# A change to a kernel

A Trainium2 kernel in raw Bass. Each change is traced through the code before it is run; then its result is given, and at the end why.

## The inputs

The reference program's inputs, by name, type and shape:

~~~text
x: float32 [50000, 128]
src: int32 [25000]
dst: int32 [25000]
edge_type_200: int32 [25000]
L0_gnn_rel_embed: float32 [200, 128]
L0_gnn_W_r1: float32 [128, 128]
L0_gnn_W_sl1: float32 [128, 128]
L0_gnn_W_el1: float32 [128, 128]
L0_gnn_W_r2: float32 [128, 128]
L0_gnn_W_sl2: float32 [128, 128]
L0_gnn_W_el2: float32 [128, 128]
L1_gnn_Wq: float32 [128, 128]
L1_gnn_bq: float32 [128]
L1_gnn_Wk: float32 [128, 128]
L1_gnn_bk: float32 [128]
L1_gnn_Wv: float32 [128, 128]
L1_gnn_bv: float32 [128]
L1_gnn_Wo: float32 [128, 128]
L1_gnn_bo: float32 [128]
L1_gnn_g1: float32 [128]
L1_gnn_b1: float32 [128]
L1_gnn_g2: float32 [128]
L1_gnn_b2: float32 [128]
L1_gnn_W1: float32 [128, 512]
L1_gnn_bf1: float32 [512]
L1_gnn_W2: float32 [512, 128]
L1_gnn_bf2: float32 [128]
~~~

## The kernel

This version passes the check below. Parts that the changes do not touch are left out, as marked.

~~~python
from contextlib import ExitStack
import concourse.bass as bass
from concourse import mybir
F32 = mybir.dt.float32
# ... lines 5 to 10 stand in the diff
P = 128
D = 128
HEADS, HD = 8, 16
FFN = 512
FCH = FFN // P
# ... lines 16 to 19 left out
GUN = 16
# ... lines 21 to 28 stand in the diff
    def ago(self, lag, total=None):
# ... lines 30 to 48 left out
        self.before = [0] * len(self)
# ... lines 50 to 54 left out
def wait(eng, sem, value):
    if not isinstance(value, int) or value > 0:
        eng.wait_ge(sem, value)
def heads(ap):
    return ap.rearrange("p (h d) -> p h d", h=HEADS)
def gnn_program(nc, x, src, dst, edge_type_200, L0_gnn_rel_embed, L0_gnn_W_r1, L0_gnn_W_sl1, L0_gnn_W_el1,
# ... lines 61 to 65 left out
    GE = -(-E // GROUP)
    T = GE * GT
    Q = T // 2
# ... lines 69 to 75 stand in the diff
        return n * GROUP if not isinstance(n, int) else min(n * GROUP, N - GROUP)
    EDGES = GE * GROUP
# ... lines 78 to 86 left out
    root = ExitStack()
    with root:
# ... lines 89 to 92 left out
        def sb(name, shape, dt=F32, ctx=root):
            return ctx.enter_context(nc.sbuf_tensor(named(name), shape, dt))
        def ps(name, ctx):
            return ctx.enter_context(nc.psum_tensor(named(name), [P, 512], F32))
        in_use = []
        def sem(name, ctx):
            in_use.append(ctx.enter_context(nc.semaphore(named(name))))
            return in_use[-1]
# ... lines 101 to 111 left out
            return ctx.enter_context(nc.Block())
# ... lines 113 to 118 stand in the diff
            eng.sem_inc(passed[{nc.sync: "sync", nc.gpsimd: "gpsimd", nc.vector: "vector"}[eng]], 1)
# ... lines 120 to 124 left out
        def edge_row(g, first, last):
            return edge_rows[2 * g:2 * g + 2, first * W:last * W].partition_broadcast(P)
        def tile_row(rows, j, kind):
            at = kind * W + (j % 2) * P
            return rows[:, j // 2, at:at + P]
# ... lines 130 to 137 stand in the diff
        w_vqk = sb("w_vqk", [D, 3 * D])
# ... lines 139 to 143 left out
        w_1 = sb("w_1", [D, FFN])
# ... lines 145 to 155 stand in the diff
        done_t = sb("done_t", [Q, W])
# ... lines 157 to 160 left out
        after = sb("after", [Q, Q])
        before = sb("before", [Q, Q])
        first_last = sb("first_last", [Q, 2 * Q])
        dst_fl = sb("dst_fl", [Q, 2])
        def prepare():
            with ExitStack() as c:
                src_i = sb("src_i", [Q, W], I32, c)
                dst_i = sb("dst_i", [Q, W], I32, c)
                type_i = sb("type_i", [Q, W], I32, c)
                row_id = sb("row_id", [Q, 1], I32, c)
                odd = sb("odd", [Q, 1], I32, c)
                prev_i = sb("prev_i", [Q, P], I32, c)
# ... lines 173 to 179 stand in the diff
                seg_f = sb("seg_f", [Q, W], F32, c)
                norm_f = sb("norm_f", [Q, W], F32, c)
# ... lines 182 to 184 left out
                rows = sb("rows", [Q, KINDS, W], U8, c)
# ... lines 186 to 197 left out
                vecs = sb("vecs", [P, 3], F32, c)
                bv_cols = sb("bv_cols", [P, P], F32, c)
                p_row = ps("p_row", c)
                p_cnt = ps("p_cnt", c)
                p_col = [ps(f"p_col{s}", c) for s in range(3)]
                p_vqk = ps("p_vqk", c)
                p_att = ps("p_att", c)
                p_bf1 = ps("p_bf1", c)
                filled = sem("filled", c)
                loaded = sem("loaded", c)
                edges_in = sem("edges_in", c)
                weights_in = sem("weights_in", c)
                consts = sem("consts", c)
# ... lines 211 to 222 left out
                turned = sem("turned", c)
# ... lines 224 to 229 left out
                def _(e):
                    e.memset(src_i[:], 0).then_inc(filled, 1)
                    e.memset(dst_i[:], N).then_inc(filled, 1)
                    e.memset(type_i[:], 0).then_inc(filled, 1)
# ... lines 234 to 240 stand in the diff
                    e.memset(head_sum[:], 1.0).then_inc(consts, 1)
# ... lines 242 to 249 stand in the diff
                    e.affine_select(out=up[:], in_=up[:], compare_op=ALU.is_gt, fill=0.0, base=0,
                                    pattern=[[1, Q]], channel_multiplier=-1).then_inc(consts, 1)
                    e.affine_select(out=down[:], in_=down[:], compare_op=ALU.is_gt, fill=0.0, base=0,
# ... lines 253 to 264 stand in the diff
                    by_row = dst[0:FULL * W].rearrange("(q i) -> q i", i=W)
                    e.dma_start(side_i[1:Q, 0:1], by_row[:, W - 1:W], allow_slow_non_contiguous=True).then_inc(edges_in, 16)
# ... lines 267 to 274 stand in the diff
                    e.wait_ge(src_ready, 1)
# ... lines 276 to 282 stand in the diff
                    for n, a in enumerate((L1_gnn_Wv, L1_gnn_Wq, L1_gnn_Wk)):
# ... lines 284 to 293 left out
                    e.dma_start(bf1[:], L1_gnn_bf1.rearrange("(c p) -> p c", p=P), allow_slow_non_contiguous=True).then_inc(loaded, 16)
                    e.wait_ge(deg_ready, 1)
# ... lines 296 to 302 stand in the diff
                    mm.then_inc(row_ready, 1)
# ... lines 304 to 313 stand in the diff
                    e.matmul(p_cnt[0:Q, 1:2], after[:], behind[:, 0:1], start=True, stop=True).then_inc(cnt_ready, 1)
# ... lines 315 to 318 left out
                    for ch in range(FCH):
                        mm = e.matmul(p_bf1[:, ch:ch + 1], w_1[:, ch * P:(ch + 1) * P], gcol[:, 3:4], start=True, stop=True)
                    mm.then_inc(bf1_ready, 1)
# ... lines 322 to 328 stand in the diff
                    def chain(ins):
                        made[0] += 1
# ... lines 331 to 341 stand in the diff
                    e.tensor_copy(dst_fl[:, 1:2], dst_f[:, W - 1:W])
                    e.tensor_copy(sides[:, 0, 0:1], side[:, 0:1])
# ... lines 344 to 358 stand in the diff
                    e.memset(same_next[:, W - 1:W], 0.0)
                    e.tensor_tensor(same_prev[:, 1:W], dst_f[:, 1:W], dst_f[:, 0:W - 1], ALU.is_equal)
# ... lines 361 to 401 left out
# ... lines 402 to 412 stand in the diff
                    e.tensor_scalar(bv_cols[:], ones[:, 0:P], bias_vqk[:, 0:1], None, ALU.mult).then_inc(bv_ready, 1)
                    e.wait_ge(bf1_ready, 1)
                    e.tensor_tensor(bf1[:], bf1[:], p_bf1[:, 0:FCH], ALU.add)
                    e.tensor_scalar(w_vqk[:], w_vqk[:], gcol[:, 0:1], None, ALU.mult)
# ... lines 417 to 426 stand in the diff
                x_dst = sb("x_dst", [P, PN, 2, D], F32, c)
                xT = sb("xT", [P, 2, GROUP], F32, c)
# ... lines 429 to 434 left out
                mv = sb("mv", [P, 4, GT, 2], F32, c)
                std = sb("std", [P, 2, GT], F32, c)
# ... lines 437 to 443 stand in the diff
                below = sb("below", [P, T], F32, c)
                base = sb("base", [P, T], F32, c)
# ... lines 446 to 465 left out
                std_ready = sem("std_ready", c)
                rstd_ready = sem("rstd_ready", c)
                shift_ready = sem("shift_ready", c)
                x1_ready = sem("x1_ready", c)
                x1_rest_ready = sem("x1_rest_ready", c)
# ... lines 471 to 474 left out
                below_ready = sem("below_ready", c)
# ... lines 476 to 480 left out
                def rows(table, g):
                    at = group_rows(g)
                    return table[at:at + GROUP]
                def at_step(n, lag):
                    return 0 <= n - lag < NG
                def search_step(n, lag):
                    return n >= lag and (n - lag) % 2 == 0 and (n - lag) // 2 < GE
                @block.gpsimd
                def _(e):
                    for m in range(NG):
                        wait(e, dst_stored[m % PN], 16 * (m // PN))
                        for j in range(2):
# ... lines 493 to 498 stand in the diff
                        if at_step(n, A + 5):
                            g = n - A - 5
                            if g == NG - 1:
# ... lines 502 to 509 stand in the diff
                            e.wait_ge(x1_rest_ready, g + 1)
                            e.dma_start(rows(both_table[:, X1, :], g).rearrange("(p a) d -> p a d", a=GT), x_in[:, g % XN, :, :])\
# ... lines 512 to 534 left out
                def _(e):
                    def pick(k, half):
                        e.wait_ge(at_least_ready, k + 1)
# ... lines 538 to 545 stand in the diff
# ... lines 546 to 549 left out
                        if at_step(n, A + 3):
# ... lines 551 to 553 left out
                            for a in range(GT):
# ... lines 555 to 564 stand in the diff
# ... lines 565 to 567 left out
                        if at_step(n, A):
# ... lines 569 to 571 left out
# ... lines 572 to 577 stand in the diff
                        e.wait_ge(picked, 2 * k + half + 1)
                        if k == 0:
                            e.wait_ge(upper_ready, 1)
                        for j in range(2):
                            t = k * GT + 2 * half + j
                            ins = e.activation(junk[:, 0, :], p_s[half][:, j * (P + 1):j * (P + 1) + P], ACT.Sign, scale=-1.0,
                                               bias=upper[:, t:t + 1], accum_out=signs[:, t:t + 1])
                            ins.then_inc(signs_ready, 1)
                            e.wait_ge(signs_ready, t + 1)
                    for n in range(STEPS):
                        if at_step(n, A + 1):
# ... lines 589 to 591 left out
                            e.activation(xT[:, g % 2, :], p_x[:], ACT.Copy).then_inc(xT_ready, 1)
# ... lines 593 to 602 left out
                        if at_step(n, A + 3):
# ... lines 604 to 606 left out
                            e.activation(low2[:, g % 2, :], p_2[g % 2][:], ACT.Copy, scale=SLOPE).then_inc(low2_ready, 1)
                        if search_step(n, A + 2):
# ... lines 609 to 616 stand in the diff
                                ins = e.activation(row, row, ACT.Identity, scale=rstd[:, g % 2, a:a + 1], bias=shift[:, g % 2, a:a + 1])
                            ins.then_inc(x1_ready, 1)
                        if at_step(n, A + 6):
                            g = n - A - 6
                            e.wait_ge(mv_ready, g + 1)
                            wait(e, rstd_ready, g - 1)
                            e.activation(std[:, g % 2, :], mv[:, g % 4, :, 1], ACT.Sqrt, bias=eps[:]).then_inc(std_ready, 1)
                @block.vector
                def _(e):
                    def count_below(k, half):
                        e.wait_ge(signs_ready, k * GT + 2 * half + 2)
                        wait(e, below_ready, 2 * k + half)
                        pair = p_s[half][:, 0:2 * (P + 1)].rearrange("p (j i) -> p j i", j=2)
                        t = k * GT + 2 * half
                        e.tensor_copy(base[:, t:t + 2], pair[:, :, P])
                        for j in range(2):
                            ins = e.tensor_scalar(junk[:, 1, :], pair[:, j, 0:P], src_col[:, t + j:t + j + 1], None, ALU.is_lt, ALU.add,
                                                  accum_out=below[:, t + j:t + j + 1])
                            ins.then_inc(place_done, 1)
                            e.wait_ge(place_done, t + j + 1)
# ... lines 637 to 648 stand in the diff
                            wait(e, sum_ready, g - 1)
# ... lines 650 to 658 stand in the diff
                            wait(e, mv_ready, g - 1)
# ... lines 660 to 665 stand in the diff
                            e.tensor_tensor(x_in[:, g % XN, :, :].rearrange("p a d -> p (a d)"), h2[:, g % 2, :],
                                            x_in[:, g % XN, :, :].rearrange("p a d -> p (a d)"), ALU.add).then_inc(sum_ready, 1)
                        if at_step(n, A + 5):
                            g = n - A - 5
                            e.wait_ge(stats_ready, g + 1)
                            wait(e, x1_rest_ready, g - 3)
# ... lines 672 to 675 left out
                        if at_step(n, A + 7):
                            g = n - A - 7
                            for a in range(ON_ACT, GT):
# ... lines 679 to 688 stand in the diff
# ... lines 689 to 700 left out
                    def chain(ins):
                        made[0] += 1
                        ins.then_inc(place_done, 1)
                        e.wait_ge(place_done, made[0])
# ... lines 705 to 719 left out
# ... lines 720 to 730 stand in the diff
                ownT = sb("ownT", [P, 2, GROUP], F32, c)
# ... lines 732 to 734 left out
                mv = sb("mv", [P, 4, GT, 2], F32, c)
# ... lines 736 to 742 stand in the diff
                rows_in = sems("rows_in", RN, c)
                own_in = sems("own_in", HN, c)
# ... lines 745 to 753 stand in the diff
# ... lines 754 to 762 left out
                std_ready = sem("std_ready", c)
                rstd_ready = sem("rstd_ready", c)
                shift_ready = sem("shift_ready", c)
# ... lines 766 to 768 left out
# ... lines 769 to 781 stand in the diff
# ... lines 782 to 788 left out
                        if at_step(n, 0):
# ... lines 790 to 797 stand in the diff
                                    .then_inc(own_in[g % HN], 16)
                            else:
                                e.dma_start(h_own[:, g % HN, :, :], edges_of(h1_table, g)).then_inc(own_in[g % HN], 16)
                                wait(e, sum_ready, g - HN + 1)
                                e.dma_start(x_dst[:, g % HN, :, :].rearrange("p j d -> p (j d)"), group_of(edge_x, g))\
                                    .then_inc(dst_in[g % HN], 16)
# ... lines 804 to 817 left out
                def _(e):
                    for n in range(STEPS):
                        if at_step(n, A + 2):
# ... lines 821 to 827 left out
                            for j in range(GT):
# ... lines 829 to 831 left out
                                else:
# ... lines 833 to 848 stand in the diff
# ... lines 849 to 863 left out
                def _(e):
                    for n in range(STEPS):
                        if at_step(n, A + 2):
                            g = n - A - 2
# ... lines 868 to 878 stand in the diff
# ... lines 879 to 882 left out
                        if l and at_step(n, A + 6):
# ... lines 884 to 886 left out
                            e.activation(std[:, g % 2, :], mv[:, g % 4, :, 1], ACT.Sqrt, bias=eps[:]).then_inc(std_ready, 1)
                        if at_step(n, A + 3):
# ... lines 889 to 891 left out
# ... lines 892 to 897 stand in the diff
                            e.wait_ge(std_ready, g + 1)
                            wait(e, row_ready, g - 1)
                            e.reciprocal(rstd[:, g % 2, :], std[:, g % 2, :]).then_inc(rstd_ready, 1)
# ... lines 901 to 907 stand in the diff
# ... lines 908 to 940 left out
                        for j in range(GT):
# ... lines 942 to 955 left out
                            if at_step(n, A + 1):
                                g = n - A - 1
                                t = g * GT + j
                                if j == 0:
                                    e.wait_ge(rows_in[g % RN], 16 * (g // RN + 1))
                                    wait(e, acc_prod, g - 1)
                                ins = e.tensor_scalar(mate[:, g % 2, j * P:(j + 1) * P], row_of(g, j, SEG), seg_col[:, t:t + 1],
# ... lines 963 to 977 stand in the diff
            with ExitStack() as c:
                rows = sb("rows", [P, SN, 2, W], U8, c)
# ... lines 980 to 983 left out
                mv = sb("mv", [P, 3, 2 * GT, 2], F32, c)
                std = sb("std", [P, 2, 2 * GT], F32, c)
                rstd = sb("rstd", [P, 2, 2 * GT], F32, c)
                shift = sb("shift", [P, 2, 2 * GT], F32, c)
# ... lines 988 to 994 left out
                rows_in = sems("rows_in", SN, c)
                dst_in = sems("dst_in", SN, c)
# ... lines 997 to 999 left out
                std_ready = sem("std_ready", c)
                rstd_ready = sem("rstd_ready", c)
                kept_ready = sem("kept_ready", c)
                shift_ready = sem("shift_ready", c)
# ... lines 1004 to 1025 left out
                def at_step(n, lag):
                    return 0 <= n - lag < GE
# ... lines 1028 to 1224 left out
                both = sb("both", [Q, HEADS, W], F32, c)
# ... lines 1226 to 1240 left out
                turned = sem("turned", c)
# ... lines 1242 to 1307 left out
                    def chain(ins):
                        made[0] += 1
                        ins.then_inc(dve_done, 1)
                        e.wait_ge(dve_done, made[0])
# ... lines 1312 to 1364 left out
        def weighted(values, alpha):
            RN, VN = 6, 9
            with ExitStack() as c:
                rows = sb("rows", [P, RN, 2, 2 * W], U8, c)
# ... lines 1369 to 1377 left out
                rows_in = sems("rows_in", RN, c)
# ... lines 1379 to 1391 left out
                def at_step(n, lag):
                    return 0 <= n - lag < GE
# ... lines 1394 to 1490 left out
        def ffn():
            with ExitStack() as c:
# ... lines 1493 to 1499 left out
                mv = sb("mv", [P, GUN, GT, 2], F32, c)
                var = sb("var", [P, 2, GT], F32, c)
                rstd = sb("rstd", [P, 2, GT], F32, c)
# ... lines 1503 to 1517 left out
                rstd_ready = sem("rstd_ready", c)
# ... lines 1519 to 1642 left out
                def _(e):
# ... lines 1644 to 1648 left out
                    def step(t):
# ... lines 1650 to 1687 left out
                        if (g := t.ago(13)):
                            e.wait_ge(rstd2_ready, g.n + 1)
# ... lines 1690 to 1698 stand in the diff
            logits = sb("logits", [P, T, 2 * HEADS], F32, att)
# ... lines 1700 to 1723 left out
~~~

## The check

Each version is built for the chip and then run in the instruction-level simulator with its race detector on. The run must end, and the outputs must be finite and agree with the reference within bounds. A version can fail by a data race, a semaphore race, a deadlock, NaN or inf, wrong values, a read of memory that it has not written, or a refusal by the build. The simulator fills memory that was never written with NaN and refuses most reads of bytes that still belong to an earlier tile. The race detector takes semaphore waits and drains, with what follows from them, as order. Queue order serves between TensorE's matmuls and transposes, except in the row-tile case below; on another engine it does not order a compute instruction's write after an earlier compute instruction's read, whatever the distance. It also counts as data races, when nothing orders them, two engines on one PSUM bank and 32-partition quadrant, reads included; two matmuls from different row tiles of one tiling mode into one bank and quadrant; and two Pool instructions in which different Q7 cores both read or both write the same 16 partitions, the cores being counted from each operand's start partition. A wait on an engine's compute instruction covers its earlier compute instructions. Most reads of SBUF or PSUM bytes last written under another tensor's name are refused, padding included.

## Change 1, to the kernel above

~~~diff
--- before.py
+++ after.py
@@ -5,6 +5,7 @@
 I32 = mybir.dt.int32
 U8 = mybir.dt.uint8
 U16 = mybir.dt.uint16
+BF16 = mybir.dt.bfloat16
 ALU = mybir.AluOpType
 ACT = mybir.ActivationFunctionType
 AX_X = mybir.AxisListType.X
@@ -21,8 +22,9 @@
 GT = 4
 GROUP = GT * P
 W = 2 * P
-TYPE, SEG, FROM_PREV, TO_NEXT = range(4)
-KINDS = 4
+SEG, FROM_PREV, TO_NEXT = range(3)
+KINDS = 3
+BYTE = 256
 class Turn:
     def __init__(self, n, k, b, total, unroll):
         self.n, self.k, self.b, self.total, self.unroll = n, k, b, total, unroll
@@ -69,7 +71,6 @@
     FULL = E // W
     REST = E - FULL * W
     assert FULL == Q - 1 and 0 < REST
-    RELS = L0_gnn_rel_embed.shape[0]
     NG = -(-N // GROUP)
     assert NG == Q
     def group_rows(n):
@@ -113,6 +114,7 @@
         def sems(name, n, ctx):
             return [sem(f"{name}{k}", ctx) for k in range(n)]
         gathered, scattered = (DmaSems([sem(f"{name}{k}", root) for k in range(10)]) for name in ("gathered", "scattered"))
+        types_in = sem("types_in", root)
         passed = {engine: sem(f"passed_{engine}", root) for engine in ("sync", "gpsimd", "vector")}
         in_use.clear()
         def gate(eng):
@@ -130,8 +132,6 @@
         ident = sb("ident", [P, P])
         eps = sb("eps", [P, 1])
         minus_half = sb("minus_half", [P, GT])
-        rel_id = sb("rel_id", [P, 2])
-        rel = sb("rel", [P, 2, D])
         w_r = [sb(f"w_r{l}", [D, D]) for l in range(2)]
         w_sl = [sb(f"w_sl{l}", [D, D]) for l in range(2)]
         w_el = [sb(f"w_el{l}", [D, D]) for l in range(2)]
@@ -145,11 +145,11 @@
         w_2 = sb("w_2", [P, FCH, D])
         bf1 = sb("bf1", [P, FCH])
         bf2 = sb("bf2", [P, 1])
-        idx = sb("idx", [P, 5, T], I32)
-        SRC, DST, AT_END, H_SRC, X_SRC = range(5)
+        idx = sb("idx", [P, 6, T], I32)
+        SRC, DST, AT_END, H_SRC, X_SRC, TYPE = range(6)
         src_col = sb("src_col", [P, T])
         first_col = sb("first_col", [Q, 2])
-        tile_step = sb("tile_step", [Q, 2, P + 1])
+        tile_step = sb("tile_step", [Q, 2, 2, P + 1], BF16)
         seg_col = sb("seg_col", [P, T])
         norm_col = sb("norm_col", [P, T])
         done_col = sb("done_col", [P, T])
@@ -173,7 +173,12 @@
                 prev_f = sb("prev_f", [Q, P], F32, c)
                 src_out = sb("src_out", [Q, W], U16, c)
                 side_i = sb("side_i", [Q, 2], I32, c)
+                step_f = sb("step_f", [Q, 2, P + 1], F32, c)
+                step_i = sb("step_i", [Q, 2, P + 1], I32, c)
+                low_i = sb("low_i", [Q, 2, P + 1], I32, c)
+                low_f = sb("low_f", [Q, 2, P + 1], F32, c)
                 src_f = sb("src_f", [Q, W], F32, c)
+                type_f = sb("type_f", [Q, W], F32, c)
                 dst_f = sb("dst_f", [Q, W], F32, c)
                 dst_in = sb("dst_in", [Q, W], F32, c)
                 end_f = sb("end_f", [Q, W], F32, c)
@@ -234,7 +239,6 @@
                     e.memset(side_i[:], -1).then_inc(filled, 1)
                     e.memset(prev_i[:], 0).then_inc(filled, 1)
                     e.iota(row_id[:], pattern=[[1, 1]], base=0, channel_multiplier=1).then_inc(filled, 1)
-                    e.memset(rel[:], 0.0).then_inc(filled, 1)
                     e.memset(ident[:], 0.0).then_inc(consts, 1)
                     e.memset(up[:], 1.0).then_inc(consts, 1)
                     e.memset(down[:], 1.0).then_inc(consts, 1)
@@ -242,8 +246,6 @@
                     e.memset(ones[:], 1.0).then_inc(consts, 1)
                     e.memset(eps[:], EPS).then_inc(consts, 1)
                     e.memset(minus_half[:], -0.5).then_inc(consts, 1)
-                    e.iota(rel_id[:], pattern=[[P, 2]], base=0, channel_multiplier=1,
-                           allow_small_or_imprecise_dtypes=True).then_inc(consts, 1)
                     e.wait_ge(consts, 4)
                     e.affine_select(out=ident[:], in_=ident[:], compare_op=ALU.not_equal, fill=1.0, base=0,
                                     pattern=[[-1, P]], channel_multiplier=1).then_inc(consts, 1)
@@ -253,12 +255,12 @@
                                     pattern=[[-1, Q]], channel_multiplier=1).then_inc(consts, 1)
                     e.affine_select(out=head_sum[:], in_=head_sum[:], compare_op=ALU.is_ge, fill=0.0, base=0,
                                     pattern=[[-HD, HEADS]], channel_multiplier=1).then_inc(consts, 1)
-                    e.wait_ge(consts, 12)
+                    e.wait_ge(consts, 11)
                     e.affine_select(out=head_sum[:], in_=head_sum[:], compare_op=ALU.is_ge, fill=0.0, base=HD - 1,
                                     pattern=[[HD, HEADS]], channel_multiplier=-1).then_inc(consts, 1)
                 @block.sync
                 def _(e):
-                    e.wait_ge(filled, 7)
+                    e.wait_ge(filled, 6)
                     for t, a in ((dst_i, dst), (src_i, src), (type_i, edge_type_200)):
                         e.dma_start(t[0:FULL, :], a[0:FULL * W].rearrange("(q i) -> q i", i=W)).then_inc(edges_in, 16)
                         e.dma_start(t[FULL:Q, 0:REST], a[FULL * W:E].rearrange("(q i) -> q i", i=REST)).then_inc(edges_in, 16)
@@ -267,8 +269,6 @@
                     e.dma_start(side_i[0:FULL - 1, 1:2], by_row[1:FULL, 0:1], allow_slow_non_contiguous=True).then_inc(edges_in, 16)
                     e.dma_start(side_i[FULL - 1:FULL, 1:2], dst[FULL * W:FULL * W + 1].rearrange("(q i) -> q i", i=1)).then_inc(edges_in, 16)
                     e.dma_start(prev_i[1:Q, :], dst[P:P + FULL * W].rearrange("(q i) -> q i", i=W)[:, 0:P]).then_inc(edges_in, 16)
-                    e.dma_start(rel[:, 0, :], L0_gnn_rel_embed[0:P, :]).then_inc(weights_in, 16)
-                    e.dma_start(rel[0:RELS - P, 1, :], L0_gnn_rel_embed[P:RELS, :]).then_inc(weights_in, 16)
                     for t, a in ((w_r[0], L0_gnn_W_r1), (w_sl[0], L0_gnn_W_sl1), (w_el[0], L0_gnn_W_el1),
                                  (w_r[1], L0_gnn_W_r2), (w_sl[1], L0_gnn_W_sl2), (w_el[1], L0_gnn_W_el2)):
                         e.dma_start(t[:], a).then_inc(weights_in, 16)
@@ -276,7 +276,7 @@
                     e.dma_start(edge_src, src_out[:]).then_inc(rows_out, 16)
                     e.wait_ge(rows_ready, 1)
                     e.dma_start(edge_rows, rows[:].rearrange("q k i -> q (k i)")).then_inc(rows_out, 16)
-                    e.wait_ge(weights_in, 8 * 16)
+                    e.wait_ge(weights_in, 6 * 16)
                     e.wait_ge(rows_out, 32)
                 @block.scalar
                 def _(e):
@@ -296,7 +296,7 @@
                     e.activation(norm_f[:], tmp[:], ACT.Sqrt).then_inc(root_ready, 1)
                 @block.tensor
                 def _(e):
-                    e.wait_ge(consts, 13)
+                    e.wait_ge(consts, 12)
                     e.wait_ge(diag_ready, 2)
                     for s in range(2):
                         mm = e.matmul(p_row[0:Q, s * Q:(s + 1) * Q], ones[0:Q, 0:Q], diag[:, s, :], start=True, stop=True)
@@ -304,10 +304,10 @@
                     def to_columns(n, t):
                         for s in range(2):
                             at = (n % 2) * T + s * Q
-                            mm = e.transpose(p_col[n // 2][:, at:at + Q], t[:, s * P:(s + 1) * P], ident[0:Q, 0:Q])
+                            mm = e.transpose((*p_col, p_row)[n // 2][:, at:at + Q], t[:, s * P:(s + 1) * P], ident[0:Q, 0:Q])
                         mm.then_inc(turned, 1)
                     e.wait_ge(cols_ready, 1)
-                    for n, t in enumerate((src_f, dst_in, end_f, seg_f, done_t)):
+                    for n, t in enumerate((src_f, dst_in, end_f, seg_f, done_t, type_f)):
                         to_columns(n, t)
                     e.wait_ge(masks_ready, 1)
                     e.matmul(p_cnt[0:Q, 0:1], before[:], ahead[:, W - 1:W], start=True, stop=True)
@@ -322,7 +322,7 @@
                     e.wait_ge(bv_ready, 1)
                     e.matmul(p_att[:, 0:D], bv_cols[:], w_o[:], start=True, stop=True).then_inc(att_ready, 1)
                     e.wait_ge(norm_ready, 1)
-                    to_columns(5, norm_f)
+                    to_columns(6, norm_f)
                 @block.vector
                 def _(e):
                     made = [0]
@@ -331,11 +331,11 @@
                         ins.then_inc(dve_done, 1)
                         e.wait_ge(dve_done, made[0])
                     e.wait_ge(edges_in, 10 * 16)
-                    e.wait_ge(consts, 13)
+                    e.wait_ge(consts, 12)
                     e.tensor_copy(src_f[:], src_i[:])
                     e.tensor_copy(src_out[:], src_i[:]).then_inc(src_ready, 1)
                     e.tensor_copy(prev_f[:], prev_i[:])
-                    e.tensor_copy(rows[:, TYPE, :], type_i[:])
+                    e.tensor_copy(type_f[:], type_i[:])
                     e.tensor_copy(side[:], side_i[:])
                     chain(e.tensor_copy(dst_f[:], dst_i[:]))
                     e.tensor_copy(dst_fl[:, 0:1], dst_f[:, 0:1])
@@ -344,15 +344,20 @@
                     e.tensor_copy(sides[:, 0, 1:2], dst_f[:, P - 1:P])
                     e.tensor_copy(sides[:, 1, 0:1], dst_f[:, P:P + 1])
                     e.tensor_copy(sides[:, 1, 1:2], side[:, 1:2])
-                    e.tensor_tensor(tile_step[:, 0, 0:P], dst_f[:, 0:P], prev_f[:], ALU.subtract)
-                    e.tensor_tensor(tile_step[:, 1, 0:P], dst_f[:, P:W], dst_f[:, 0:P], ALU.subtract)
+                    e.tensor_tensor(step_f[:, 0, 0:P], dst_f[:, 0:P], prev_f[:], ALU.subtract)
+                    e.tensor_tensor(step_f[:, 1, 0:P], dst_f[:, P:W], dst_f[:, 0:P], ALU.subtract)
                     e.tensor_scalar(odd[:], row_id[:], 1, None, ALU.bitwise_and)
-                    e.memset(tile_step[:, 1, P:P + 1], 1.0)
+                    e.memset(step_f[:, 1, P:P + 1], 1.0)
                     e.tensor_copy(first_col[:, 0:1], dst_f[:, 0:1])
                     chain(e.tensor_copy(first_col[:, 1:2], dst_f[:, P:P + 1]))
-                    chain(e.tensor_scalar(tile_step[:, 0, P:P + 1], odd[:], float(GT - GROUP), float(GROUP - GT + 1), ALU.mult, ALU.add))
-                    e.memset(tile_step[0:1, 0, P:P + 1], 0.0)
+                    chain(e.tensor_scalar(step_f[:, 0, P:P + 1], odd[:], float(GT - GROUP), float(GROUP - GT + 1), ALU.mult, ALU.add))
+                    e.memset(step_f[0:1, 0, P:P + 1], 0.0)
                     chain(e.memset(first_col[0:1, 0:1], -1.0))
+                    chain(e.tensor_copy(step_i[:], step_f[:]))
+                    chain(e.tensor_scalar(low_i[:], step_i[:], BYTE - 1, None, ALU.bitwise_and))
+                    chain(e.tensor_copy(low_f[:], low_i[:]))
+                    e.tensor_copy(tile_step[:, :, 1, :], low_f[:])
+                    e.tensor_tensor(tile_step[:, :, 0, :], step_f[:], low_f[:], ALU.subtract)
                     for s in range(2):
                         e.tensor_scalar(diag[:, s, :], ident[0:Q, 0:Q], dst_fl[:, s:s + 1], None, ALU.mult).then_inc(diag_ready, 1)
                     e.memset(same_prev[:, 0:1], 0.0)
@@ -402,11 +407,11 @@
                     e.reciprocal(norm_f[:], norm_f[:]).then_inc(norm_ready, 1)
                     def columns(n):
                         at = (n % 2) * T
-                        return p_col[n // 2][:, at:at + T].rearrange("p (c q) -> p c q", c=2)
+                        return (*p_col, p_row)[n // 2][:, at:at + T].rearrange("p (c q) -> p c q", c=2)
                     def by_half(t):
                         return t.rearrange("p (q c) -> p c q", c=2)
-                    e.wait_ge(turned, 5)
-                    for n, t in ((0, idx[:, SRC, :]), (0, src_col[:]), (1, idx[:, DST, :]), (2, idx[:, AT_END, :]), (3, seg_col[:])):
+                    e.wait_ge(turned, 6)
+                    for n, t in ((0, idx[:, SRC, :]), (0, src_col[:]), (1, idx[:, DST, :]), (2, idx[:, AT_END, :]), (3, seg_col[:]), (5, idx[:, TYPE, :])):
                         e.tensor_copy(by_half(t), columns(n))
                     e.wait_ge(vecs_ready, 1)
                     chain(e.tensor_tensor(bias_vqk[:], p_vqk[:, 0:3], vecs[:], ALU.add))
@@ -417,10 +422,10 @@
                     e.tensor_scalar(w_1[:], w_1[:], gcol[:, 2:3], None, ALU.mult)
                     e.wait_ge(att_ready, 1)
                     e.tensor_copy(att_bias[:], p_att[:, 0:D])
-                    e.wait_ge(turned, 6)
+                    e.wait_ge(turned, 7)
                     e.tensor_copy(by_half(done_col[:]), columns(4))
-                    e.tensor_copy(by_half(norm_col[:]), columns(5))
-        def dense():
+                    e.tensor_copy(by_half(norm_col[:]), columns(6))
+        def dense(e_h):
             XN, PN, SN = 16, 8, 4
             with ExitStack() as c:
                 x_in = sb("x_in", [P, XN, GT, D], F32, c)
@@ -437,7 +442,7 @@
                 rstd = sb("rstd", [P, 2, GT], F32, c)
                 shift = sb("shift", [P, 2, GT], F32, c)
                 srcs = sb("srcs", [Q, SN, 2, W], U16, c)
-                at_least = sb("at_least", [Q, 2, 2, GROUP], F32, c)
+                at_least = sb("at_least", [Q, 2, 2, GROUP], BF16, c)
                 junk = sb("junk", [P, 2, P], F32, c)
                 upper = sb("upper", [P, T], F32, c)
                 signs = sb("signs", [P, T], F32, c)
@@ -493,6 +498,10 @@
                             e.indirect_dma_start(out=x_dst[:, m % PN, j, :], out_offset=None, in_=x,
                                                  in_offset=bass.IndirectOffsetOnAxis(ap=idx[:, DST, 2 * m + j:2 * m + j + 1], axis=0))\
                                 .then_inc(gathered[m % PN], 16)
+                        for t in (2 * m, 2 * m + 1):
+                            e.indirect_dma_start(out=e_h[:, t, :], out_offset=None, in_=L0_gnn_rel_embed,
+                                                 in_offset=bass.IndirectOffsetOnAxis(ap=idx[:, TYPE, t:t + 1], axis=0))\
+                                .then_inc(types_in, 16)
                 @block.sync
                 def _(e):
                     for n in range(STEPS):
@@ -502,8 +511,8 @@
                                 e.wait_ge(h1_stored[(g - 1) % 3], 16 * ((g - 1) // 3 + 1))
                             e.wait_ge(h1_ready, g + 1)
                             e.dma_start(rows(h1_table, g).rearrange("(p a) d -> p (a d)", a=GT), h1_rows[:, g % 3, :]).then_inc(h1_stored[g % 3], 16)
-                        if at_step(n, A + 8):
-                            g = n - A - 8
+                        if at_step(n, A + 9):
+                            g = n - A - 9
                             if g == NG - 1:
                                 e.wait_ge(x1_stored[(g - 1) % XN], 16 * ((g - 1) // XN + 1))
                             e.wait_ge(x1_ready, g + 1)
@@ -538,8 +547,9 @@
                         wait(e, below_ready, 2 * k + half - 1)
                         for j in (2 * half, 2 * half + 1):
                             for s in range(2):
-                                mm = e.matmul(p_s[half][:, (j % 2) * (P + 1):(j % 2 + 1) * (P + 1)], at_least[:, k % 2, s, j * P:(j + 1) * P],
-                                              tile_step[:, s, :], start=(s == 0), stop=(s == 1))
+                                for byte in range(2):
+                                    mm = e.matmul(p_s[half][:, (j % 2) * (P + 1):(j % 2 + 1) * (P + 1)], at_least[:, k % 2, s, j * P:(j + 1) * P],
+                                                  tile_step[:, s, byte, :], start=(s + byte == 0), stop=(s + byte == 2))
                         mm.then_inc(picked, 1)
                     for n in range(STEPS):
                         if at_step(n, A + 2):
@@ -555,10 +565,6 @@
                                 mm = e.matmul(p_2[g % 2][:, a * D:(a + 1) * D], h1T[:, g % 2, a * P:(a + 1) * P], w_el[1][:],
                                               start=True, stop=True)
                             mm.then_inc(prod2, 1)
-                        if search_step(n, A + 1):
-                            pick((n - A - 1) // 2, 0)
-                        if search_step(n, A + 2):
-                            pick((n - A - 2) // 2, 1)
                         if at_step(n, A + 3):
                             g = n - A - 3
                             wait(e, h1_ready, g)
@@ -572,6 +578,10 @@
                             for a in range(GT):
                                 mm = e.transpose(p_x[:, a * P:(a + 1) * P], x_in[:, g % XN, a, :], ident[:])
                             mm.then_inc(x_turned, 1)
+                        if search_step(n, A + 1):
+                            pick((n - A - 1) // 2, 0)
+                        if search_step(n, A + 2):
+                            pick((n - A - 2) // 2, 1)
                 @block.scalar
                 def _(e):
                     def count_signs(k, half):
@@ -609,8 +619,8 @@
                             count_signs((n - A - 2) // 2, 0)
                         if search_step(n, A + 3):
                             count_signs((n - A - 3) // 2, 1)
-                        if at_step(n, A + 7):
-                            g = n - A - 7
+                        if at_step(n, A + 8):
+                            g = n - A - 8
                             e.wait_ge(shift_ready, g + 1)
                             for a in range(ON_ACT):
                                 row = x_in[:, g % XN, a, :]
@@ -637,12 +647,10 @@
                         e.sem_inc(below_ready, 1)
                     e.tensor_scalar(upper[:], src_col[:], 0.5, None, ALU.add).then_inc(upper_ready, 1)
                     for n in range(STEPS):
-                        if at_step(n, A + 7):
-                            g = n - A - 7
-                            e.wait_ge(std_ready, g + 1)
-                            wait(e, x1_ready, g - 1)
-                            wait(e, x1_rest_ready, g - 1)
-                            e.reciprocal(rstd[:, g % 2, :], std[:, g % 2, :]).then_inc(rstd_ready, 1)
+                        if search_step(n, A + 3):
+                            count_below((n - A - 3) // 2, 0)
+                        if search_step(n, A + 4):
+                            count_below((n - A - 4) // 2, 1)
                         if at_step(n, A + 4):
                             g = n - A - 4
                             e.wait_ge(low2_ready, g + 1)
@@ -650,9 +658,10 @@
                             e.tensor_tensor(h2[:, g % 2, :], low2[:, g % 2, :], p_2[g % 2][:], ALU.max).then_inc(h2_ready, 1)
                         if at_step(n, A + 7):
                             g = n - A - 7
-                            e.wait_ge(rstd_ready, g + 1)
-                            e.scalar_tensor_tensor(out=shift[:, g % 2, :], in0=mv[:, g % 4, :, 0], scalar=-1.0, in1=rstd[:, g % 2, :],
-                                                   op0=ALU.mult, op1=ALU.mult).then_inc(shift_ready, 1)
+                            e.wait_ge(std_ready, g + 1)
+                            wait(e, x1_ready, g - 1)
+                            wait(e, x1_rest_ready, g - 1)
+                            e.reciprocal(rstd[:, g % 2, :], std[:, g % 2, :]).then_inc(rstd_ready, 1)
                         if at_step(n, A + 5):
                             g = n - A - 5
                             e.wait_ge(sum_ready, g + 1)
@@ -660,6 +669,11 @@
                             for a in range(GT):
                                 ins = e.bn_stats(stats[:, g % 2, a, :], x_in[:, g % XN, a, :])
                             ins.then_inc(stats_ready, 1)
+                        if at_step(n, A + 7):
+                            g = n - A - 7
+                            e.wait_ge(rstd_ready, g + 1)
+                            e.scalar_tensor_tensor(out=shift[:, g % 2, :], in0=mv[:, g % 4, :, 0], scalar=-1.0, in1=rstd[:, g % 2, :],
+                                                   op0=ALU.mult, op1=ALU.mult).then_inc(shift_ready, 1)
                         if at_step(n, A + 4):
                             g = n - A - 4
                             e.wait_ge(h2_ready, g + 1)
@@ -679,10 +693,6 @@
                                 row = x_in[:, g % XN, a, :]
                                 ins = e.tensor_scalar(row, row, mv[:, g % 4, a, 0:1], rstd[:, g % 2, a:a + 1], ALU.subtract, ALU.mult)
                             ins.then_inc(x1_rest_ready, 1)
-                        if search_step(n, A + 3):
-                            count_below((n - A - 3) // 2, 0)
-                        if search_step(n, A + 4):
-                            count_below((n - A - 4) // 2, 1)
                         if search_step(n, A):
                             k = (n - A) // 2
                             e.wait_ge(srcs_in[k % SN], 16 * (k // SN + 1))
@@ -720,11 +730,10 @@
         def layer(l, e_h):
             RN, HN, ON = 8, 6, 8
             with ExitStack() as c:
-                rows = sb("rows", [P, RN, 2, (3 - l) * W], U8, c)
+                rows = sb("rows", [P, RN, 2, 2 * W], U8, c)
                 h_src = sb("h_src", [P, HN, GT, D], F32, c)
                 h_own = sb("h_own", [P, HN, GT, D], F32, c)
                 x_dst = sb("x_dst", [P, HN, GT, D], F32, c) if l else None
-                hotT = sb("hotT", [P, 2, 2, GROUP], F32, c) if l == 0 else None
                 msg = sb("msg", [P, 2, GT, D], F32, c) if l == 0 else None
                 mate = sb("mate", [P, 2, GROUP], F32, c)
                 accT = sb("accT", [P, 2, GROUP], F32, c)
@@ -736,7 +745,6 @@
                 std = sb("std", [P, 2, GT], F32, c)
                 rstd = sb("rstd", [P, 2, GT], F32, c)
                 shift = sb("shift", [P, 2, GT], F32, c)
-                p_e = [ps(f"p_e{s}", c) for s in range(2)]
                 p_own = [ps(f"p_own{s}", c) for s in range(2)]
                 p_acc = [ps(f"p_acc{s}", c) for s in range(2)]
                 p_h = [ps(f"p_h{s}", c) for s in range(2)]
@@ -745,9 +753,6 @@
                 dst_in = sems("dst_in", HN, c) if l else None
                 stored = sems("stored", ON, c)
                 copied = sem("copied", c)
-                hot_ready = sem("hot_ready", c)
-                e_prod = sem("e_prod", c)
-                e_ready = sem("e_ready", c)
                 msg_ready = sem("msg_ready", c)
                 mate_ready = sem("mate_ready", c)
                 acc_prod = sem("acc_prod", c)
@@ -769,13 +774,12 @@
                 A = 4
                 OUT = A + (5 if l == 0 else 9)
                 STEPS = GE + OUT + 1
-                KIND0 = l
                 CHUNKS = 50
                 RUN = N // CHUNKS
                 def at_step(n, lag):
                     return 0 <= n - lag < GE
                 def row_of(g, j, kind):
-                    return tile_row(rows[:, g % RN, :, :], j, kind - KIND0)
+                    return tile_row(rows[:, g % RN, :, :], j, kind)
                 @block.sync
                 def _(e):
                     for n in range(STEPS):
@@ -790,8 +794,7 @@
                             g = n
                             wait(e, acc_ready, GT * (g - RN + 1))
                             wait(e, mate_ready, g - RN + 1)
-                            wait(e, hot_ready, g - RN + 1 if l == 0 else 0)
-                            e.dma_start(rows[:, g % RN, :, :], edge_row(g, KIND0, 3)).then_inc(rows_in[g % RN], 16)
+                            e.dma_start(rows[:, g % RN, :, :], edge_row(g, SEG, FROM_PREV + 1)).then_inc(rows_in[g % RN], 16)
                             wait(e, own_turned, g - HN + 1)
                             if l == 0:
                                 e.dma_start(h_own[:, g % HN, :, :].rearrange("p j d -> p (j d)"), group_of(edge_x, g))\
@@ -833,16 +836,6 @@
                                     e.matmul(p_acc[g % 2][:, at], e_h[:, g * GT + j, :], mate[:, g % 2, at], start=True, stop=False)
                                     mm = e.matmul(p_acc[g % 2][:, at], h_src[:, g % HN, j, :], mate[:, g % 2, at], start=False, stop=True)
                             mm.then_inc(acc_prod, 1)
-                        if l == 0 and at_step(n, A):
-                            g = n - A
-                            e.wait_ge(hot_ready, g + 1)
-                            wait(e, e_ready, g - 1)
-                            for j in range(GT):
-                                at = slice(j * P, (j + 1) * P)
-                                e.matmul(p_e[g % 2][:, at], hotT[:, g % 2, 0, at], rel[:, 0, :], start=True, stop=False)
-                                mm = e.matmul(p_e[g % 2][:, at], hotT[0:RELS - P, g % 2, 1, at], rel[0:RELS - P, 1, :],
-                                              start=False, stop=True)
-                            mm.then_inc(e_prod, 1)
                         if at_step(n, A + 1):
                             g = n - A - 1
                             e.wait_ge(own_in[g % HN], 16 * (g // HN + 1))
@@ -868,11 +861,6 @@
                             e.wait_ge(own_turned, g + 1)
                             wait(e, h_prod, g - 1)
                             e.activation(ownT[:, g % 2, :], p_own[g % 2][:], ACT.Copy).then_inc(ownT_ready, 1)
-                        if l == 0 and at_step(n, A):
-                            g = n - A
-                            e.wait_ge(e_prod, g + 1)
-                            e.activation(e_h[:, g * GT:(g + 1) * GT, :].rearrange("p j d -> p (j d)"), p_e[g % 2][:], ACT.Copy)\
-                                .then_inc(e_ready, 1)
                         if l and at_step(n, A + 8):
                             g = n - A - 8
                             e.wait_ge(shift_ready, g + 1)
@@ -892,6 +880,8 @@
                             e.activation(low[:, g % 2, :], p_h[g % 2][:], ACT.Copy, scale=SLOPE).then_inc(low_ready, 1)
                 @block.vector
                 def _(e):
+                    if l == 0:
+                        e.wait_ge(types_in, 16 * T)
                     for n in range(STEPS):
                         if l and at_step(n, A + 7):
                             g = n - A - 7
@@ -901,7 +891,6 @@
                         if l == 0 and at_step(n, A + 1):
                             g = n - A - 1
                             e.wait_ge(gathered[g % HN], gathered.after(g % HN, GT * (g // HN + 1)))
-                            e.wait_ge(e_ready, g + 1)
                             wait(e, acc_prod, g - 1)
                             e.tensor_tensor(msg[:, g % 2, :, :].rearrange("p j d -> p (j d)"),
                                             e_h[:, g * GT:(g + 1) * GT, :].rearrange("p j d -> p (j d)"),
@@ -963,15 +952,6 @@
                                                       norm_col[:, t:t + 1], ALU.is_equal, ALU.mult)
                                 if j == GT - 1:
                                     ins.then_inc(mate_ready, 1)
-                        if l == 0 and at_step(n, A - 1):
-                            g = n - A + 1
-                            e.wait_ge(rows_in[g % RN], 16 * (g // RN + 1))
-                            wait(e, e_prod, g - 1)
-                            types = rows[:, g % RN, :, TYPE * W:(TYPE + 1) * W]
-                            hot = hotT[:, g % 2, :, :].rearrange("p k (q i) -> p k q i", q=2)
-                            e.tensor_scalar(hot[:, 0], types, rel_id[:, 0:1], None, ALU.is_equal)
-                            e.tensor_scalar(hot[0:RELS - P, 1], types[0:RELS - P], rel_id[0:RELS - P, 1:2], None, ALU.is_equal)\
-                                .then_inc(hot_ready, 1)
             gathered.passed(HN, GE, GT)
         def attention(values, logits):
             SN, ON = 6, 4
@@ -1690,9 +1670,9 @@
                             norm_rows(res[:, g.k, :], xs[:, g.k, :, X1, :], mv2[:, g.k], rstd2[:, g.k % 2], res_ready)
                     over_tiles(e, NG, GUN, LAG, step)
         prepare()
-        dense()
         with ExitStack() as edges:
             e_h = sb("e_h", [P, T, D], F32, edges)
+            dense(e_h)
             for l in range(2):
                 layer(l, e_h)
         with ExitStack() as att:
~~~

### Trace

**Step 1. Inventory, in the diff's order.**
- `BF16` is added. The kinds shrink to `SEG, FROM_PREV, TO_NEXT = range(3)`, and `BYTE` is added. `RELS`, `rel` and `rel_id` go.
- Root semaphore `types_in` is new. `idx` gains row `TYPE` = 5. `tile_step` becomes bf16 `[Q, 2, 2, P + 1]`.
- `prepare` gains `step_f`, `step_i`, `low_i`, `low_f` and `type_f`. Counts change: `filled` 7→6, `weights_in` 8→6, `consts` 12/13→11/12, `turned` 5/6→6/7. `p_row` takes a seventh transpose.
- `dense(e_h)`: `at_least` is bf16. There are type gathers into `e_h`, an x1 store lag of 9, an ACT x1 lag of 8, picks moved last on PE, counts moved first on DVE, and reciprocal and shift moved.
- `layer`: `rows` is two kinds wide; the hot, `p_e`, `e_prod` and `e_ready` code goes; a `types_in` wait is added.
- Main: `e_h` is allocated before `dense`.

**Step 2. Do the lowered counts in `prepare` still match?**
- `filled`: `src_i`, `dst_i`, `type_i`, `side_i`, `prev_i` and `row_id` give 6. It matches.
- `consts`: ident, up, down and head_sum give 4. Ones, eps and minus_half give 7. Four selects give 11, and the last select gives 12. The wait of 11 precedes the second `head_sum` select, which needs the first one.
- `weights_in`: the loop loads six tensors, which is 96 = `6 * 16`.

All agree.

**Step 3. DVE order around `step_f`.** Both subtracts and the memset of `step_f[:, 1, P:P + 1]` come before `chain(e.tensor_copy(first_col[:, 1:2] ...))`, whose wait covers earlier DVE work. The column write is chained. The memset of `step_f[0:1, 0, P:P + 1]` is covered by the chained `first_col` memset. `step_i`, `low_i` and `low_f` are each chained, so every read follows its write. Does any reader of `tile_step` sit in this block? None is printed; the picks are in `dense`.

**Step 4. Is the byte split exact?** The low part is 0 to 255, and bf16's 8 significant bits hold it. The high part is `step_f - low_f`, a multiple of 256. Node ids fit uint16 (`src_out`), so its quotient is at most 255 in magnitude and also fits. A negative step masks to its two's-complement low byte, and the difference stays a multiple of 256. For column P the even value is `GROUP - GT + 1` = 509 = 256 + 253, and the odd value is 1. `at_least` appears from its name to hold 0 or 1; the lines writing it are left out.

The matmul flags: (s, byte) runs (0,0), (0,1), (1,0), (1,1), with sums 0, 1, 1, 2. `start` holds only at the first and `stop` only at the last. One group per column range runs to its end before the next starts, so the bit-clearing rule on the Trainium skill's PSUM page does no harm. Both operands are bf16.

**Step 5. Transposes into `(*p_col, p_row)`.** n = 0,1 use p_col0; 2,3 use p_col1; 4 (done) and 5 (type) use p_col2 at 0 and T; 6 (norm) uses `p_row` at 0. `columns(n)` uses the same index. DVE reads n = 0,1,2,3,5 after `turned` 6, when PE has left those banks. The later transpose n = 6 goes to `p_row`.

Could anything still be reading the old `p_row`? PE waits `norm_ready`, which the last `norm_f` reciprocal raises. The reader of `p_row` is in left-out lines; the printed `row_ready`, masks, count and norm names suggest that it precedes. DVE reads `columns(6)` after `turned` 7. `type_f` is copied before the first chain, well ahead of `cols_ready`.

**Step 6. Type gathers.** Loop m in range(NG), with `NG == Q` and `T = 2Q`. Trips: m = 0 gives t = 0,1; m = 1 gives 2,3; m = Q−1 gives T−2, T−1. So T gathers add 16·T in all, and DVE waits `16 * T`. The only printed wait is for the total, so the Trainium skill's DMA-page warning about two DMAs sharing a semaphore is avoided. `types_in` is created before `in_use.clear()`, beside `gathered`, so later clears of that list pass it by.

Padding edges have type 0 (`memset(type_i[:], 0)`), a valid row. Each gather fills all 128 partitions of `e_h[:, t, :]`, so no byte stays unwritten.

Readers: in layer 0, DVE reads `e_h` for `msg` behind its wait. PE reads `e_h` with `h_src` in the matmul pair; the branch line is left out, but `msg` exists only for l == 0, so the pair appears to be layer 1's. It is then ordered through DVE's layer-0 work.

**Step 7. Layer rows.** The load is `edge_row(g, SEG, FROM_PREV + 1)`, which is kinds 0 to 1, 2W wide, matching `[P, RN, 2, 2 * W]`. `tile_row` uses kind 0 or 1 directly. `hot_ready` leaves the reuse wait along with its only reader. Layer 0 loses the early `rows_in` wait in the hot code, but the `mate` code has its own at j == 0. Removed `e_prod` and `e_ready` waits leave with their increments. Whether `attention` and `weighted` name kinds by symbol is left out.

**Step 8. Dense pipeline, waits per step.** DVE at step n, g = n−A−7: `std_ready` g+1 comes from ACT step n−1. `x1_ready` g−1 means group g−2, which ACT now does at g−2+A+8 = n−1. That ACT work needs `shift_ready` g−1, from DVE step n−2. No cycle. `rstd` and `shift` slots g%2 were last read by x1 of g−2, which this wait and the one for `x1_rest_ready` g−1 (DVE's own rows, which read `rstd`) cover together.

Picks: `pick(k, 0)` at n = 2k+A+1 waits `below_ready` 2k−1, i.e. `count_below(k−1, 0)` at the same n, now at the head of DVE's step. That needs signs from ACT step n−1 and a pick from PE step n−2. `pick(k, 1)` at 2k+A+2 likewise pairs with `count_below(k−1, 1)`. PE's transposes now precede the picks; the printed ACT copy of step n needs PE's step n−1. For k = 0 the waits are trivial.

**Step 9. The later x1 store.** The last store needs n = NG−1+A+9, so `STEPS` must be at least NG+A+9. Dense's `STEPS` and A are left out. The old lag needed NG+A+8; layer's `STEPS = GE + OUT + 1` carries one spare trip, and the same habit here would just suffice. A reload of `x_in` slot g%16 must also come no earlier than the store of g−16, which asks A+9 not to exceed about 16. This stays open, not a finding.

**Step 10. Memory.** `e_h` costs 512·T bytes in `dense`, where `x_in` is 32 KiB. The total cannot be formed, though `at_least` halves. `e_h` reuses bytes of `prepare`, but its gathers write before any read.

**Step 11. Forecast.** No printed line yields a fault. The riskiest new access is layer 0's DVE read of `e_h`, closed by `e.wait_ge(types_in, 16 * T)`. The remaining doubt is the unseen `STEPS`, which would show as a deadlock or missing rows. A pass is expected.

Verdict before the run: it passes the check (chance of passing: 77 in 100).

### Result

The version passed the check. It also gave the right result on a Trainium2 chip.

## Why change 1 passed

A near version failed with a data race:

~~~text
PsumBankConflict: PSUM bank conflict (core 0): DVE READ(p_vqk_1) and the earlier PE WRITE(p_vqk_1) both use PSUM bank 6, partitions 0-31, and nothing orders them: the earlier instruction is PE instruction #23 and engine DVE is only synchronized with PE instructions through #19.
Prior Instruction I-148 :  PE Matmult out=[dt.float32@p_vqk_1_set+11:[[512, 128], [1, 1]]] in=[dt.float32@gcol_1_set+3:[[4, 128], [1, 1]], dt.float32@w_1_1_set+384:[[512, 128], [1, 128]]] start_tensor_calc=True stop_tensor_calc=True tile_size=(128, 128) tile_position=(0, 0)  update:S[bf1_ready_1]++1
[cut]
~~~

From that version to this one (the hunks that bear on the fault; 12 others are left out):

~~~diff
--- before.py
+++ after.py
@@ -205,8 +205,8 @@
                 p_row = ps("p_row", c)
                 p_cnt = ps("p_cnt", c)
-                p_col = [ps(f"p_col{s}", c) for s in range(4)]
+                p_col = [ps(f"p_col{s}", c) for s in range(3)]
                 p_vqk = ps("p_vqk", c)
                 p_att = ps("p_att", c)
-                p_bf1 = p_vqk[:, 8:8 + FCH]
+                p_bf1 = ps("p_bf1", c)
                 filled = sem("filled", c)
                 loaded = sem("loaded", c)
@@ -305,5 +305,5 @@
                         for s in range(2):
                             at = (n % 2) * T + s * Q
-                            mm = e.transpose(p_col[n // 2][:, at:at + Q], t[:, s * P:(s + 1) * P], ident[0:Q, 0:Q])
+                            mm = e.transpose((*p_col, p_row)[n // 2][:, at:at + Q], t[:, s * P:(s + 1) * P], ident[0:Q, 0:Q])
                         mm.then_inc(turned, 1)
                     e.wait_ge(cols_ready, 1)
@@ -408,5 +408,5 @@
                     def columns(n):
                         at = (n % 2) * T
-                        return p_col[n // 2][:, at:at + T].rearrange("p (c q) -> p c q", c=2)
+                        return (*p_col, p_row)[n // 2][:, at:at + T].rearrange("p (c q) -> p c q", c=2)
                     def by_half(t):
                         return t.rearrange("p (q c) -> p c q", c=2)
@@ -418,5 +418,5 @@
                     e.tensor_scalar(bv_cols[:], ones[:, 0:P], bias_vqk[:, 0:1], None, ALU.mult).then_inc(bv_ready, 1)
                     e.wait_ge(bf1_ready, 1)
-                    e.tensor_tensor(bf1[:], bf1[:], p_bf1, ALU.add)
+                    e.tensor_tensor(bf1[:], bf1[:], p_bf1[:, 0:FCH], ALU.add)
                     e.tensor_scalar(w_vqk[:], w_vqk[:], gcol[:, 0:1], None, ALU.mult)
                     e.tensor_scalar(w_1[:], w_1[:], gcol[:, 2:3], None, ALU.mult)
~~~

The seventh transposed column is where the change could break. Three `p_col` banks hold six columns, two each. `p_row`, `p_cnt`, three `p_col`, `p_vqk`, `p_att` and `p_bf1` already make eight banks, and the Trainium skill's PSUM page gives eight.

The near version took a fourth `p_col` and made `p_bf1 = p_vqk[:, 8:8 + FCH]`. Its message names the PE write: `p_vqk_1_set+11` is 8 + 3 with `w_1_1_set+384`, the last of the four bf1 matmuls. The DVE read is likely `chain(e.tensor_tensor(bias_vqk[:], p_vqk[:, 0:3], vecs[:], ALU.add))`, which stands before `e.wait_ge(bf1_ready, 1)`. DVE knew PE only through #19, and the write is #23, four later. The columns differ, but the message and the PSUM page both judge by bank and 32-partition quadrant, so disjoint columns protect nothing.

Here `p_bf1 = ps("p_bf1", c)` keeps its own bank, as in the passing kernel, and `(*p_col, p_row)[n // 2]` puts `norm_f` into `p_row`. PE returns to that bank after `e.wait_ge(norm_ready, 1)`, and DVE reads it after `e.wait_ge(turned, 7)`. The earlier reader of `p_row` is left out; no race was reported there.

The trace in hindsight. Step 5 decided it: it put `norm_f` in `p_row` and found `norm_ready` and `turned` 7 around it. It left `p_bf1`'s separate bank unexamined, and step 11 ranked the `e_h` read as riskier.

One bound is false. Step 4: "its quotient is at most 255 in magnitude" holds for steps from 0 to 65535; for −65535 the low byte is 1 and the high part −65536, quotient −256, which bf16 still holds.

Left-out lines or guesses carried step 4 (the values in `at_least`), step 5 (the reader of `p_row`), step 6 (the PE branch), step 7 (kinds in later stages), step 9 (`STEPS`, A) and step 10 (the reuse of `prepare`'s bytes). The pass settles step 9's trip count and slot reuse, and the space, for the shapes run.

To carry over. When a change needs one more PSUM tile and all eight banks are taken, check for each shared bank that every access by another engine is ordered with it, whatever the columns; prefer a bank whose earlier use a wait already closes.
